# A change to a kernel

A Trainium2 kernel in raw Bass. Each change is traced through the code before it is run; then its result is given, and at the end why.

## The inputs

From the reference program:

~~~python
kernel_name = 'mk_flamingo_gated_d1_seqx_r2_3d3e7c'
~~~

The reference program's inputs, by name, type and shape:

~~~text
x: float32 [8, 224, 1024]
ctx_2048: float32 [8, 750, 1024]
g_xattn: float32 [1]
g_ffn: float32 [1]
L0_xattn_Wq: float32 [1024, 1024]
L0_xattn_Wk: float32 [1024, 1024]
L0_xattn_Wv: float32 [1024, 1024]
L0_ffn_w1: float32 [2816, 1024]
L0_ffn_w2: float32 [2816, 1024]
L0_ffn_w3: float32 [1024, 2816]
~~~

## The kernel

This version passes the check below. Parts that the changes do not touch are left out, as marked.

~~~python
from contextlib import ExitStack
import concourse.bass as bass
from concourse import mybir
ALU = mybir.AluOpType
ACT = mybir.ActivationFunctionType
AX_X = mybir.AxisListType.X
F32 = mybir.dt.float32
F32R = mybir.dt.float32r
F16 = mybir.dt.float16
BF16 = mybir.dt.bfloat16
P = 128
B, S, D = 8, 224, 1024
# ... lines 13 to 15 left out
KC = D // P
TOK = B * S
NT = TOK // P
KT, KW = 6, 125
G, HG = 4, 8
GC = HG * DH
U = G * B
# ... lines 23 to 37 left out
FJ = F // P
BLK = 7
HD = D // 2
CW = TOK // 4
NSP = 2 * FJ
# ... lines 43 to 53 left out
def wait(eng, sem, n):
    if not isinstance(n, int) or n > 0:
        eng.wait_ge(sem, n)
def flamingo_kernel(nc, x_d, ctx_d, wq_d, wkv_d, wffn_d, gates_d, out_d):
# ... lines 58 to 62 left out
    top = ExitStack()
    def sem(name):
        return top.enter_context(nc.semaphore(name))
    def sb(scope, name, shape, dt):
        return scope.enter_context(nc.sbuf_tensor(name, shape, dt))
    with top:
# ... lines 69 to 94 left out
        wsc = sb(top, "wsc", [P, G], F32)
        winv = sb(top, "winv", [P, G], F32)
        keps = sb(top, "keps", [P, G, NC], F32)
        unsc = sb(top, "unsc", [P, G, B], F32)
        cst = sb(top, "cst", [P, 2, 6], F32)
        cag = sb(top, "cag", [P, 2, 2], F32)
        cve = sb(top, "cve", [P, 1], F32)
        crs = sb(top, "crs", [P, 2, 1], F32)
        ps = top.enter_context(nc.psum_tensor("ps", [P, 8, 512], F32))
        def bank(b, dt=F32):
            v = ps[:, b, :]
            return v if dt == F32 else v.bitcast(dt)
        wkraw_scope = ExitStack()
# ... lines 108 to 133 left out
        qnat = sb(pa, "qnat", [P, 2, 16, 4, DH], F16)
# ... lines 135 to 142 left out
        pb = ExitStack()
# ... lines 144 to 146 left out
        qT = sb(pb, "qT", [P, 2, HG, S], F16)
        pf = sb(pb, "pf", [P, 6, 2 * S], F32)
        phi = sb(pb, "phi", [P, 6, 2, QW], F16)
        plo = sb(pb, "plo", [P, 6, 2, QW], F16)
        ksq = sb(pb, "ksq", [P, HG, DH], F32)
        khat = sb(pb, "khat", [P, HG, DH], F32)
        knat = sb(pb, "knat", [P, 2, HG, 4, DH], F16)
        kss = sb(pb, "kss", [P, HG], F32)
        kms = sb(pb, "kms", [P, HG], F32)
        krs = sb(pb, "krs", [P, HG], F32)
        gbuf = sb(pb, "gbuf", [P, D], F32)
        pb.close()
        ab.close()
        pc = ExitStack()
        xT = [sb(pc, "xT0", [P, 2, BLK, 4, CW], F16)]
        wraw = [None, sb(pc, "wraw1", [P, 2, D], F32)]
        sb(pc, "pc_unused", [P, HB + FJ * D + FJ * 2 * MP - 2 * BLK * 4 * CW - 4 * D], F16)
        wraw[0] = sb(pc, "wraw0", [P, 2, D], F32)
        wneg = sb(pc, "wneg", [P, D], BF16)
# ... lines 166 to 178 stand in the diff
        hid0 = sb(pd, "hid0", [P, FJ, 2, MP], F16)
        hraw = sb(pd, "hraw", [P, FJ // 2, MP], F32)
        hid = (hid0, sb(pd, "hid1", [P, FJ, 2, MP], F16))
        x1b = sb(pd, "x1b", [P, 2, D], F32)
# ... lines 183 to 195 left out
        q_saved = [sem(f"q_saved{i}") for i in range(2)]
# ... lines 197 to 204 left out
        kt_in = [sem(f"kt_in{i}") for i in range(2)]; knat_clear = sem("knat_clear")
        pad_ready = sem("pad_ready")
        gw_in = sem("gw_in")
        chi_ready = sem("chi_ready"); clo_ready = sem("clo_ready"); kv_ready = sem("kv_ready")
        ksq_ready = sem("ksq_ready"); kss_ready = sem("kss_ready"); kms_ready = sem("kms_ready")
# ... lines 210 to 220 left out
        stage_in = [sem(f"stage_in{i}") for i in range(3)]
        lmv_ready = sem("lmv_ready"); lve_ready = sem("lve_ready")
# ... lines 223 to 238 stand in the diff
        y_ready = sem("y_ready"); ob_ready = sem("ob_ready")
        out_saved = [sem(f"out_saved{i}") for i in range(2)]
        def tiles_of_x(eng, step):
            for i in range(NT):
# ... lines 243 to 250 left out
        def attends(k, r, lag):
            return (k >= 2 or (k == 1 and r >= lag)) and k <= U or (k == U + 1 and r < lag)
        def behind(k, t, n):
            if k == 0:
# ... lines 255 to 262 stand in the diff
            rows = ca[0:LT, (2 * b + q % 2) % 4, :]
            return rows[:, HD:D] if q == 3 else rows
        def pair_width(q):
            return HD if q == 3 else D
# ... lines 267 to 270 left out
        def splits(u, t):
            if u == 0 and t < KT - 1:
                return [t + 1]
            if u % G == G - 1 and u < U - 1:
                return [(u // G + 1) * KT + t]
# ... lines 276 to 287 stand in the diff
            return 4 * n + which
        def tail_step(k, r):
            return (k - U) * NQ + r if k >= U else -1
# ... lines 291 to 310 left out
        def phase_b_over(eng):
            eng.wait_ge(pv_done, NQ * U)
            eng.wait_ge(o_ready, 8 * U)
        block = top.enter_context(nc.Block())
        @block.sync
        def _(sp):
# ... lines 317 to 327 left out
            def save_q(h):
                i, c = h // 2, h % 2
                sp.wait_ge(qlo_ready, h + 1)
                sp.dma_start(q_d[i * P:i * P + P, 16 * c:16 * c + 16, :, :].rearrange("t h a d -> t (h a d)"),
                             qnat[:, c, :, :, :].rearrange("p h a d -> p (h a d)")).then_inc(q_saved[c], 16)
# ... lines 333 to 338 left out
            def step_a(i, par, last):
                if i == NT - 1:
                    sp.wait_ge(xT_ready, NT)
# ... lines 342 to 355 left out
            sp.wait_ge(q_ready, 2 * NT)
            load_ctx(2)
            save_q(2 * NT - 1)
            load_ctx(3)
            load_ctx(4)
            load_ctx(5)
# ... lines 362 to 369 stand in the diff
                b, qt = i // 2, i % 2
                wait(sp, cnl_ready, 4 * (b - 1))
# ... lines 372 to 374 left out
            def x1_save(i):
                t0 = LT * i
                sp.wait_ge(att_ready, (G * (i // 2) + G - 1) * 2 + i % 2 + 1)
                sp.dma_start(x1_d[t0:t0 + LT, :], ca[0:LT, i % 4, :]).then_inc(x1_saved[i % 4], 16)
            def cn_save(ld):
                w = pair_width(ld % 4)
                sp.wait_ge(cnl_ready, ld + 1)
                sp.dma_start(cn_d[ld // 4, ld % 4, :, :, 0:w], cn[0:LT, :, 0:w]).then_inc(cn_saved, 16)
            def turn_x(ld, parts=(0, 1)):
                b, q = ld // 4, ld % 4
                n = pair_width(q) // HD
                cols = slice(b % (B // 2) * LT, b % (B // 2) * LT + LT)
                sp.wait_ge(cn_saved, 16 * (ld + 1))
                for part in parts:
                    sp.dma_start_transpose(
                        xT[b // (B // 2)][:, part, 2 * q:2 * q + n, :, cols].rearrange("p m k t -> p (m k) t"),
                        cn_d[b, q, :, part, 0:n * HD]).then_inc(xt_in[b], 16)
            def turn_k(v, tt):
                T = v * KT + tt
                sp.wait_ge(klo_ready, T + 1)
                if tt == 0 and v >= 2:
# ... lines 396 to 401 stand in the diff
            def load_qT(u, par, b, g):
                if u >= 2:
                    sp.wait_ge(s_ready, (u - 1) * NQ)
                sp.dma_start_transpose(qT[:, par, :, :], q_d[b * S:b * S + S, HG * g:HG * g + HG, :, :].rearrange(
                    "t h a d -> t (h a d)")).then_inc(q_in[par], 16)
            def unit_b(u, par, k, b, g):
                if projects(k):
# ... lines 409 to 416 left out
                    else:
# ... lines 418 to 423 left out
                        if u == 2:
                            sp.wait_ge(wklo_ready, KC * G)
                            x_load(0)
                            x_load(1)
                        turn_k(u - 1, 4)
# ... lines 429 to 434 stand in the diff
                            cn_save(4 * b - 4)
                        load_gates(gates_of_unit[0])
                        if g == G - 1 and b < B - 1:
                            load_ctx((b + 1) * KT + 4)
                        turn_k(u, 0)
# ... lines 440 to 468 stand in the diff
                    sp.wait_ge(kv_ready, KT * U)
                    load_w(0)
# ... lines 471 to 487 stand in the diff
                wait(sp, hlo2_ready, 2 * m + ch)
                sp.dma_start(hraw[:, :, :], hid_d[:, FJ // 2 * ch:FJ // 2 * ch + FJ // 2, m * MP:m * MP + MP]).then_inc(hraw_in, 16)
            def save_w12(j):
                sp.wait_ge(wquant_ready, 2 * j + 2)
                sp.dma_start(w12_d[j, :, :, :], w12q[:, j % 2, :, :, :].rearrange("p m k n -> p m (k n)")
                             ).then_inc(w12_saved[j % 2], 16)
            def load_w12(j):
                sp.wait_ge(h_ready, product(FJ + j - 2, P4))
                sp.wait_ge(t_ready, combo(FJ + j - 2, T4))
                sp.dma_start(w12q[:, j % 2, :, :, :].rearrange("p m k n -> p m (k n)"), w12_d[j, :, :, :]
                             ).then_inc(w12_in[j % 2], 16)
            def load_w3(j):
                wait(sp, w3_ready, j - 1)
                sp.dma_start(wraw[0][:, j % 2, :], wffn_d[FJ + j // 2, :, j % 2, :]).then_inc(w3_in[j % 2], 16)
# ... lines 502 to 521 stand in the diff
                sp.wait_ge(w12_saved[i], 8 * FJ)
            load_w12(0)
            for half in range(2):
                save_hid(FJ - 1, half)
            load_w12(1)
            for n in range(FJ, NSP):
# ... lines 528 to 534 left out
                if n == EARLY_SPLIT[0] - 2:
                    for i in range(2):
                        sp.wait_ge(hid_saved[i], 16 * FJ)
                    sp.wait_ge(wquant_ready, 2 * FJ)
# ... lines 539 to 543 left out
            for i in range(2):
                sp.wait_ge(hid_saved[i], 16 * NSP)
# ... lines 546 to 552 left out
            sp.wait_ge(h_ready, product(NSP - 1, P4))
# ... lines 554 to 574 left out
        def _(pool):
# ... lines 576 to 658 left out
            def ln_rstd(i):
# ... lines 660 to 662 left out
                pool.tensor_tensor(cve[0:LT, :], cag[0:LT, s, 1:2], lneps[0:LT, :], ALU.add).then_inc(lve_ready, 1)
# ... lines 664 to 670 left out
            def ln_combine(b, n):
# ... lines 672 to 675 left out
                if n == 0:
                    pool.tensor_tensor(e[:, lo], e[:, lo], o[:, lo], ALU.subtract).then_inc(comb_ready, 1)
                    pool.wait_ge(comb_ready, 4 * b + 1)
                    pool.tensor_tensor(o[:, lo], o[:, lo], o[:, hi], ALU.add).then_inc(comb_ready, 1)
                else:
                    pool.tensor_tensor(o[:, hi], o[:, hi], e[:, lo], ALU.subtract).then_inc(comb_ready, 1)
                    pool.wait_ge(comb_ready, 4 * b + 3)
                    pool.tensor_tensor(e[:, hi], e[:, hi], o[:, hi], ALU.subtract).then_inc(comb_ready, 1)
            def unit_b(u, par, k, b, g):
                for t in range(KT):
# ... lines 686 to 695 left out
                    if w_late(u) and t == W_B_SUM[u] + 1:
# ... lines 697 to 712 stand in the diff
                    q = LATE_LOW.index(n)
                    ln_low(B - 1, q)
                    if q < 2:
                        ln_combine(B - 1, q)
        @block.scalar
        def _(act):
# ... lines 719 to 726 left out
            for n in range(2 * KC):
                kc, cols = n % KC, slice(512 * (n // KC), 512 * (n // KC) + 512)
                act.wait_ge(wq_in[kc], 16 * (n // KC + 1))
                act.activation(wqhi[:, kc, cols], wqraw[:, kc, :], ACT.Copy).then_inc(wqhi_ready, 1)
# ... lines 731 to 746 left out
            def ctx_high(n):
                act.wait_ge(ctx_in[n % 3], 16 * (n // 3 + 1))
                if n >= RING:
                    act.wait_ge(kv_ready, last_use(n - RING))
                act.activation(cpair[:, n % RING, 0, :, 0:KW], craw[:, n % 3, :, :], ACT.Copy,
                               scale=csc[:, n:n + 1]).then_inc(chi_ready, 1)
            def half(h, c):
# ... lines 754 to 758 left out
            def half_high(h, c):
                act.wait_ge(qhat_ready, h + 1)
                wait(act, q_saved[c], 16 * (h // 2))
# ... lines 762 to 794 left out
            def unit_b(u, par, k, b, g):
                for r in range(NQ):
                    t, j = r // 4, r % 4
                    Tb = u * KT + (t - 1)
# ... lines 799 to 822 left out
                    if j == 3 and behind(k, t, 1):
                        act.wait_ge(khat_ready, Tb + 1)
                        if Tb == 0:
                            act.wait_ge(knat_clear, 1)
                        wait(act, kt_in[Tb % 2], 16 * (Tb // 2))
                        act.activation(knat[0:KW, pt, :, 0::2, :], khat[0:KW, :, :].unsqueeze(2).to_broadcast([KW, HG, 2, DH]),
                                       ACT.Copy).then_inc(khi_ready, 1)
# ... lines 830 to 834 left out
                    if (r - OLAG) % 6 == 0 and attends(k, r, OLAG):
# ... lines 836 to 838 left out
                        if w == 0:
                            wait(act, att_ready, (u - 2) * 2)
                            if k == 1:
                                act.wait_ge(wssq_ready, WQ * G)
                        for qt in range(2):
                            c0 = 2 * VW * qt
                            act.activation(oraw[0:LT, op, qt, 2 * pr:2 * pr + 2, :],
                                           bank(6 + pr % 2)[0:LT, c0:c0 + 2 * VW].rearrange(
                                               "p (h d) -> p h d", d=VW), ACT.Copy).then_inc(o_ready, 1)
# ... lines 848 to 866 left out
                    if j == 3:
                        for bb, q in ln_at(u, t, LN_HIGH):
                            ln_high(bb, q)
# ... lines 870 to 884 stand in the diff
                if m == 0 and ch == 0:
                    act.wait_ge(h_ready, product(FJ - 1, P4))
                if m == 1 and ch == 0:
                    act.wait_ge(h_ready, product(NSP - 1, P4))
                    act.wait_ge(t_ready, combo(NSP - 1, T4))
                    act.wait_ge(w3_ready, FJ)
# ... lines 891 to 912 stand in the diff
        @block.vector
        def _(dve):
# ... lines 915 to 922 left out
            def x_norm2(i, par):
                dve.wait_ge(xrs_ready, i + 1)
                wait(dve, xT_ready, i)
                dve.tensor_scalar(xn[:, :], xraw[:, par, :], bag[:, par, 0:1], xrs[:, par, :], ALU.subtract,
                                  ALU.mult).then_inc(xn_ready, 1)
            def x_low(i, par):
                dve.wait_ge(xhi_ready, i + 1)
                dve.tensor_tensor(xlo[:, par, :], ps[:, 0:2, :].rearrange("p b n -> p (b n)"),
                                  xhi[:, par, :].bitcast(F32), ALU.subtract).then_inc(xlo_ready, 1)
# ... lines 932 to 935 left out
            for n in range(2 * KC):
# ... lines 937 to 940 left out
                dve.tensor_tensor(wqlo[:, kc, cols], wqraw[:, kc, :], wqhi[:, kc, cols].bitcast(F32),
                                  ALU.subtract).then_inc(wqlo_ready, 1)
# ... lines 943 to 948 left out
            def w_norm(g, sums):
                dve.wait_ge(wsum_ready, g + 1)
                dve.tensor_reduce(wsum[:, g:g + 1], sums, AX_X, ALU.add).then_inc(wfr_step, 1)
# ... lines 952 to 954 left out
            def w_tables(g):
                dve.wait_ge(wsc_ready, g + 1)
                dve.scalar_tensor_tensor(out=winv[:, g:g + 1], in0=wfr[:, g:g + 1], scalar=1.0 / V_UNIT,
                                         in1=wsc[:, g:g + 1], op0=ALU.mult, op1=ALU.mult).then_inc(wtab_step, 1)
# ... lines 959 to 963 left out
            def ctx_norms(n):
                dve.wait_ge(csum_ready, n + 1)
                dve.tensor_scalar(cfr[:, CB * n:CB * n + CB], bank(5)[:, 256 + CB * n:256 + CB * n + CB], SQ_MIN, SQ_UNIT,
                                  ALU.max, ALU.mult).then_inc(cfr_ready, 1)
            def ctx_tables(n):
# ... lines 969 to 978 left out
                dve.scalar_tensor_tensor(out=by_batch(cvf), in0=by_batch(cinv), scalar=V_UNIT,
                                         in1=cmin[:, bs].unsqueeze(2).to_broadcast([P, 2, KT]),
                                         op0=ALU.mult, op1=ALU.mult).then_inc(ctab_step, 1)
            def ctx_low(n):
# ... lines 983 to 985 left out
                dve.scalar_tensor_tensor(out=cpair[:, n % RING, 1, :, 0:KW], in0=craw[:, n % 3, :, :],
                                         scalar=csc[:, n:n + 1], in1=cpair[:, n % RING, 0, :, 0:KW],
                                         op0=ALU.mult, op1=ALU.subtract).then_inc(clo_ready, 1)
            def half_sums(h):
                dve.wait_ge(qsq_ready, h + 1)
                wait(dve, qrs_ready, h)
                dve.tensor_reduce(qss[:, :], qsq[:, :, :], AX_X, ALU.add).then_inc(qss_ready, 1)
            def half_norm(h, c):
                dve.wait_ge(qrs_ready, h + 1)
                wait(dve, qlo_ready, h)
                dve.scalar_tensor_tensor(out=qhat[:, :, :], in0=bank(q_bank(h)).rearrange("p (h d) -> p h d", d=DH),
                                         scalar=ROOT, in1=qrs[:, :].unsqueeze(2).to_broadcast([P, 16, DH]),
                                         op0=ALU.mult, op1=ALU.mult).then_inc(qhat_ready, 1)
# ... lines 999 to 1035 left out
            dve.memset(val[:, :, :, :, 2 * DH:VW], 1.0).then_inc(v3_ready, 1)
            ctx_tables(NC // CB - 1)
# ... lines 1038 to 1046 stand in the diff
                wait(dve, lmv_ready, i)
                for c in range(2):
# ... lines 1049 to 1057 left out
            def ternary(dst, src, m, done):
                count = sum(quantised.values())
                wait(dve, wquant_ready, quantised["w12"])
                wait(dve, w3_ready, quantised["w3"])
                dve.tensor_scalar(wneg[:, :], src, thr[:, 2, m:m + 1], None, ALU.is_lt).then_inc(wneg_ready, 1)
                dve.wait_ge(wneg_ready, count + 1)
                dve.scalar_tensor_tensor(out=dst, in0=src, scalar=thr[:, 1, m:m + 1], in1=wneg[:, :],
                                         op0=ALU.is_gt, op1=ALU.subtract).then_inc(done, 1)
            quantised = {"w12": 0, "w3": 0}
# ... lines 1067 to 1078 stand in the diff
                if j == 0:
                    dve.wait_ge(h_ready, product(FJ - 1, P4))
                ternary(w3q[:, j, :], wraw[0][:, j % 2, :], 2, w3_ready)
                quantised["w3"] += 1
            def combos(n):
                w, t = w12q[:, n % 2, :, :, :], wT[:, n % 2, :, :, :]
                if n < FJ:
                    dve.wait_ge(wquant_ready, 2 * n + 2)
                else:
                    dve.wait_ge(w12_in[n % 2], 16 * ((n - FJ) // 2 + 1))
                if n >= 2:
# ... lines 1090 to 1098 stand in the diff
                dve.wait_ge(gsum_ready, 2 * WPAIRS)
                dve.tensor_reduce(gmat[:, :], gsum[:, :].rearrange("p (m n) -> p m n", m=3), AX_X, ALU.add
                                  ).then_inc(gmat_ready, 1)
            def thresholds():
# ... lines 1103 to 1106 left out
                dve.tensor_scalar(thr[:, 1, :], thr[:, 0, :], 0.5, None, ALU.mult).then_inc(thr_step, 1)
                dve.tensor_scalar(thr[:, 2, :], thr[:, 0, :], -0.5, None, ALU.mult).then_inc(thr_step, 1)
                dve.wait_ge(thr_step, 3)
            def unit_b(u, par, k, b, g):
                for r in range(NQ):
                    t, j = r // 4, r % 4
                    Tb = u * KT + (t - 1)
# ... lines 1114 to 1126 left out
                    if j == 0 and behind(k, t, 2):
                        dve.wait_ge(khi_ready, Tb)
                        dve.tensor_tensor(knat[0:KW, 1 - pt, :, 1::2, :],
                                          khat[0:KW, :, :].unsqueeze(2).to_broadcast([KW, HG, 2, DH]),
                                          knat[0:KW, 1 - pt, :, 0::2, :], ALU.subtract).then_inc(klo_ready, 1)
                    if j == 0 and behind(k, t, 1):
# ... lines 1133 to 1138 stand in the diff
                                                 in0=bank(pt)[0:KW, GC:2 * GC].rearrange("p (h d) -> p h d", d=DH),
                                                 scalar=cvf[0:KW, nb:nb + 1],
                                                 in1=val[0:KW, vp, vt, :, DH:2 * DH], op0=ALU.mult, op1=ALU.subtract
# ... lines 1142 to 1145 left out
                    if j == 2 and behind(k, t, 1):
                        dve.wait_ge(krs_ready, Tb + 1)
                        wait(dve, klo_ready, Tb)
                        dve.scalar_tensor_tensor(
                            out=khat[0:KW, :, :], in0=bank(pt)[0:KW, 0:GC].rearrange("p (h d) -> p h d", d=DH),
                            scalar=ROOT, in1=krs[0:KW, :].unsqueeze(2).to_broadcast([KW, HG, DH]),
                            op0=ALU.mult, op1=ALU.mult).then_inc(khat_ready, 1)
# ... lines 1153 to 1163 left out
                    if attends(k, r, SHIFT + 1):
                        e = r - SHIFT - 1
                        dve.wait_ge(phi_ready, (u - 1) * NQ + e + 1)
                        dve.tensor_tensor(plo[0:KW, e % 6, :, 0:S],
                                          pf[0:KW, e % 6, :].rearrange("p (t n) -> p t n", t=2),
                                          phi[0:KW, e % 6, :, 0:S], ALU.subtract).then_inc(plo_ready, 1)
# ... lines 1170 to 1178 left out
            def hidden_low(m, ch):
                rows = slice(FJ // 2 * ch, FJ // 2 * ch + FJ // 2)
# ... lines 1181 to 1227 stand in the diff
                for tt in range(2):
                    dve.wait_ge(y_ready, m * 2 + tt + 1)
# ... lines 1230 to 1232 left out
                    b0 = 4 * par + 2 * tt
                    dve.scalar_tensor_tensor(out=ob[:, tt, :], in0=ps[:, b0:b0 + 2, :].rearrange("p b n -> p (b n)"),
                                             scalar=tanhs[:, 1:2], in1=x1b[:, tt, :], op0=ALU.mult,
                                             op1=ALU.add).then_inc(ob_ready, 1)
# ... lines 1237 to 1242 left out
        def _(pe):
# ... lines 1244 to 1284 left out
            def block_product(n, bk, blk, weights, first):
                x = xT[n // FJ]
                for kc in range(4):
                    for part in range(2):
                        mm = pe.matmul(bank(4 * (n % 2) + bk)[:, 0:CW], weights[:, kc, :], x[:, part, blk, kc, :],
                                       start=(first and kc == 0 and part == 0), stop=(kc == 3 and part == 1),
                                       skip_group_check=not first)
                mm.then_inc(h_ready, 1)
            def superpiece(n):
                w, t = w12q[:, n % 2, :, :, :], wT[:, n % 2, :, :, :]
                if n < FJ:
                    pe.wait_ge(wquant_ready, 2 * n + 1)
                else:
                    pe.wait_ge(w12_in[n % 2], 16 * ((n - FJ) // 2 + 1))
# ... lines 1299 to 1324 stand in the diff
                    T = u * KT + t
                    pt = (par * KT + t) % 2
                    if k == U and r == 7:
                        pe.wait_ge(gmat_ready, 1)
                        pe.wait_ge(khat_ready, KT * U)
                        pe.wait_ge(v3_ready, KT * U + 1)
                        pe.matmul(bank(0)[:, 0:3], ones[:, :], gmat[:, :], start=True, stop=True
                                  ).then_inc(gall_ready, 1)
                    if projects(k):
# ... lines 1334 to 1346 left out
                        if j == 3:
                            mm.then_inc(kv_ready, 1)
                    if attends(k, r, SHIFT):
# ... lines 1350 to 1353 left out
                        if e in (0, 2):
                            v = u - 1 if e >= 0 else u - 2
                            for i in range(2):
                                pe.wait_ge(kt_in[i], 16 * (KT // 2 * v + 2 + e // 2))
# ... lines 1358 to 1367 left out
                    if attends(k, r, SHIFT + LAG):
# ... lines 1369 to 1375 left out
                        if e == 0:
                            pe.wait_ge(v3_ready, u * KT + 1)
# ... lines 1378 to 1397 left out
            pe.wait_ge(p_ready, U * NQ)
            pe.wait_ge(khat_ready, KT * U)
            pe.wait_ge(v3_ready, KT * U + 1)
            pe.wait_ge(thr_step, 3)
# ... lines 1402 to 1408 stand in the diff
                    if not first:
                        pe.wait_ge(ob_ready, m * 2 + tt - 3)
                    for c in range(2):
                        for j in range(FJ):
                            for part in range(2):
                                mm = pe.matmul(bank(4 * par + 2 * tt + c),
                                               hid[par][:, j, part, P * tt:P * tt + P],
                                               w3q[:, j, 512 * c:512 * c + 512],
# ... lines 1417 to 1424 stand in the diff
                result(pair * 2 + 1, 1, False)
                result(pair * 2 + 2, 0, False)
def kernel(x, ctx_2048, g_xattn, g_ffn, L0_xattn_Wq, L0_xattn_Wk, L0_xattn_Wv, L0_ffn_w1, L0_ffn_w2, L0_ffn_w3):
# ... lines 1428 to 1434 left out
    w12 = [np.asarray(w).reshape(FJ, P, KC, P).transpose(0, 3, 2, 1).reshape(FJ, P, D)
# ... lines 1436 to 1452 left out
~~~

## The check

Each version is built for the chip and then run in the instruction-level simulator with its race detector on. The run must end, and the outputs must be finite and agree with the reference within bounds. A version can fail by a data race, a semaphore race, a deadlock, NaN or inf, wrong values, a read of memory that it has not written, or a refusal by the build. The simulator fills memory that was never written with NaN and refuses most reads of bytes that still belong to an earlier tile. The race detector takes semaphore waits and drains, with what follows from them, as order. Queue order serves between TensorE's matmuls and transposes, except in the row-tile case below; on another engine it does not order a compute instruction's write after an earlier compute instruction's read, whatever the distance. It also counts as data races, when nothing orders them, two engines on one PSUM bank and 32-partition quadrant, reads included; two matmuls from different row tiles of one tiling mode into one bank and quadrant; and two Pool instructions in which different Q7 cores both read or both write the same 16 partitions, the cores being counted from each operand's start partition. A wait on an engine's compute instruction covers its earlier compute instructions. Most reads of SBUF or PSUM bytes last written under another tensor's name are refused, padding included.

## Change 1, to the kernel above

~~~diff
--- before.py
+++ after.py
@@ -166,13 +166,11 @@
         w12q = sb(pc, "w12q", [P, 2, 2, KC, P], BF16)
         wT = sb(pc, "wT", [P, 2, 4, 4, P], BF16)
         xT.append(sb(pc, "xT1", [P, 2, BLK, 4, CW], F16))
-        prod = sb(pc, "prod", [P, 2, 3, CW], F32)
-        u2 = sb(pc, "u2", [P, 2, CW], F32)
-        s57 = sb(pc, "s57", [P, CW], F32)
-        c21 = sb(pc, "c21", [P, CW], F32)
-        c22 = sb(pc, "c22", [P, CW], F32)
+        kept = sb(pc, "kept", [P, 2, 4, CW], F32)
+        c11 = sb(pc, "c11", [P, 2, CW], F32)
         sg = sb(pc, "sg", [P, 2, CW], F32)
         hf = sb(pc, "hf", [P, 2, 2, CW], F32)
+        wraw.append(sb(pc, "wraw2", [P, 2, D], F32))
         pc.close()
         pd = ExitStack()
         w3q = sb(pd, "w3q", [P, FJ, D], BF16)
@@ -223,16 +221,16 @@
         lrs_ready = sem("lrs_ready"); cn_ready = sem("cn_ready"); cnh_ready = sem("cnh_ready")
         cnl_ready = sem("cnl_ready"); comb_ready = sem("comb_ready"); cnT_ready = sem("cnT_ready")
         xnTa_ready = sem("xnTa_ready"); xnTd_ready = sem("xnTd_ready")
-        w_in = [sem(f"w_in{i}") for i in range(2)]
+        w_in = [sem(f"w_in{i}") for i in range(3)]
         wneg_ready = sem("wneg_ready"); wquant_ready = sem("wquant_ready")
         w12_saved = [sem(f"w12_saved{i}") for i in range(2)]
         w12_in = [sem(f"w12_in{i}") for i in range(2)]
         w3_in = [sem(f"w3_in{i}") for i in range(2)]; w3_ready = sem("w3_ready")
         xt_in = [sem(f"xt_in{i}") for i in range(B)]; hraw_in = sem("hraw_in"); hlo2_ready = sem("hlo2_ready"); hhi2_ready = sem("hhi2_ready")
-        t_ready = sem("t_ready"); prod_copied = sem("prod_copied"); s57_ready = sem("s57_ready")
-        u2_ready = sem("u2_ready"); c12_ready = sem("c12_ready"); c21_ready = sem("c21_ready"); c22_ready = sem("c22_ready")
-        h_ready = sem("h_ready"); sg_ready = sem("sg_ready"); hf_ready = sem("hf_ready")
-        hh_ready = sem("hh_ready"); hl_ready = sem("hl_ready")
+        t_ready = sem("t_ready"); kept_ready = sem("kept_ready")
+        c11_ready = sem("c11_ready"); c12_ready = sem("c12_ready"); c22_ready = sem("c22_ready")
+        h_ready = sem("h_ready")
+        sg_ready = [sem(f"sg_ready{i}") for i in range(2)]; hf_ready = [sem(f"hf_ready{i}") for i in range(2)]
         hid_saved = [sem(f"hid_saved{i}") for i in range(2)]
         hid_in = [sem(f"hid_in{i}") for i in range(2)]
         x1_in = [sem(f"x1_in{i}") for i in range(2)]
@@ -255,8 +253,8 @@
                 return t >= n
             return k < U or (k == U and t < n)
         LN_STATS, LN_RSTD, LN_NORM = (4, 5), (5, 6), (6, 7)
-        LN_HIGH, LN_LOW = (6, 9, 13, 15), (7, 11, 14, 17)
-        LN_COMB = (8, 12)
+        LN_HIGH, LN_LOW = (6, 9, 18, 20), (7, 10, 19, 21)
+        LN_COMB = (8, 11)
         def ln_at(u, t, times):
             return [(b, n) for b in range(B - 1) for n, at in enumerate(times) if (G * b + G + 1) * KT + at == u * KT + t]
         def block_pair(b, q):
@@ -276,12 +274,12 @@
             return []
         LATE_STATS, LATE_NORM, LATE_LOW = (0, 1), (2, 3), (4, 5, 6, 7)
         EARLY_SPLIT = (FJ + 8, FJ + 12)
-        def x_early(u, part):
-            if u == U - 1:
-                return {0: range(0, 4), 1: range(4, 8), 2: range(8, 12)}[part]
-            return range(12, 16) if u == U else ()
-        P1, P5, P7, P6, P2, P3, P4 = range(1, 8)
-        T1, T3, T2, T4 = range(1, 5)
+        X_EARLY = {U - 3: ((0, 0), (1, 0)), U - 2: ((2, 0), (3, 0), (0, 1)), U - 1: ((1, 1), (2, 1))}
+        def x_early(u, slot):
+            return [(4 * slot + q, part) for q, part in X_EARLY.get(u, ())]
+        P1, P5, P6, P3, P7, P2, P4 = range(1, 8)
+        T1, T2, T3, T4 = range(1, 5)
+        KEPT = ((P1, 0), (P5, 1), (P6, 0), (P7, 0))
         def product(n, which):
             return 7 * n + which
         def combo(n, which):
@@ -362,8 +360,8 @@
             for c in range(2):
                 sp.wait_ge(q_saved[c], 16 * NT)
             def load_w(j):
-                s = j % 2
-                wait(sp, wquant_ready, 2 * (j - 1))
+                s = j % 3
+                wait(sp, wquant_ready, 2 * (j - 2))
                 for m in range(2):
                     sp.dma_start(wraw[s][:, m, :], wffn_d[m * (FJ // 2) + j // 2, :, j % 2, :]).then_inc(w_in[s], 16)
             def x_load(i):
@@ -396,6 +394,9 @@
                     sp.wait_ge(s_ready, (v - 1) * NQ)
                 sp.dma_start_transpose(kst[:, v % 2, :, P * tt:P * tt + P],
                                        knat[:, T % 2, :, :, :].rearrange("p h a d -> p (h a d)")).then_inc(kt_in[T % 2], 16)
+            def early_rows(u, slot):
+                for ld, part in x_early(u, slot):
+                    turn_x(ld, (part,))
             def load_gates(m):
                 wait(sp, gsum_ready, m)
                 sp.dma_start(gbuf[:, :], wffn_d[m // 2, :, m % 2, :]).then_inc(gw_in, 16)
@@ -429,6 +430,9 @@
                         if g == G - 1 and b < B - 1:
                             load_ctx((b + 1) * KT + 3)
                         turn_k(u - 1, 5)
+                        if u in X_EARLY:
+                            sp.wait_ge(kv_ready, KT * u)
+                        early_rows(u, 0)
                         if u == 1:
                             load_w_kv(3)
                         if g == 2 and b >= 1:
@@ -440,29 +444,24 @@
                         load_qT(u, par, b, g)
                         if g == G - 1 and b < B - 1:
                             load_ctx((b + 1) * KT + 5)
-                        if g == G - 1 and b >= 1:
-                            cn_save(4 * b - 2)
-                        if u == U - 1:
-                            sp.wait_ge(kv_ready, KT * (U - 1))
-                        for ld in x_early(u, 0):
-                            turn_x(ld, (0, 1) if ld % 4 < 3 else (0,))
+                        early_rows(u, 1)
                         turn_k(u, 1)
-                        for ld in x_early(u, 1):
-                            turn_x(ld, (0, 1) if ld % 4 < 3 else (0,))
                         for m in gates_of_unit[1:-1]:
                             load_gates(m)
+                        early_rows(u, 2)
+                        if g == 0 and b >= 2:
+                            cn_save(4 * b - 6)
                         turn_k(u, 2)
                         load_gates(gates_of_unit[-1])
-                        for ld in x_early(u, 2):
-                            turn_x(ld, (0, 1) if ld % 4 < 3 else (0,))
+                        early_rows(u, 3)
                         if g == 1 and b >= 1:
                             x1_save(2 * b - 2)
                             x1_save(2 * b - 1)
                         turn_k(u, 3)
                         if g == 2 and b >= 1:
                             cn_save(4 * b - 3)
-                        if g == G - 1 and b >= 1:
-                            cn_save(4 * b - 1)
+                        if g == 0 and b >= 2:
+                            cn_save(4 * b - 5)
                 if k == U:
                     turn_k(U - 1, 4)
                     turn_k(U - 1, 5)
@@ -471,17 +470,18 @@
                     for bb in range(B // 2):
                         turn_x(4 * bb + 3, (1,))
                     load_w(1)
-                    for ld in x_early(U, 0):
-                        turn_x(ld, (0, 1) if ld % 4 < 3 else (0,))
+                    cn_save(4 * B - 6)
+                    cn_save(4 * B - 5)
             for u in range(U):
                 unit_b(u, u % 2, min(u, 2), u // G, u % G)
             unit_b(U, 0, U, None, None)
             phase_b_over(sp)
+            load_w(2)
             x1_save(NL - 2)
             x1_save(NL - 1)
             def save_hid(n, half):
                 c, j = n // FJ, n % FJ
-                sp.wait_ge(hf_ready, 2 * n + half + 1)
+                sp.wait_ge(hf_ready[half], n + 1)
                 sp.dma_start(hid_d[:, j, :].rearrange("p (b h r) -> p b h r", h=2, r=LT)[:, 4 * c:4 * c + 4, half, :],
                              hf[:, n % 2, half, :].rearrange("p (b r) -> p b r", r=LT)).then_inc(hid_saved[n % 2], 16)
             def load_hraw(m, ch):
@@ -502,20 +502,20 @@
             save_w12(0)
             later = list(range(2 * B, 4 * B - 4))
             for n in range(FJ):
+                if n + 3 < FJ:
+                    load_w(n + 3)
                 if n:
                     for half in range(2):
                         save_hid(n - 1, half)
                 if n + 1 < FJ:
                     save_w12(n + 1)
-                if n + 2 < FJ:
-                    load_w(n + 2)
                 if n - 1 in LATE_LOW:
                     cn_save(4 * B - 4 + LATE_LOW.index(n - 1))
                     later.append(4 * B - 4 + LATE_LOW.index(n - 1))
                 if later:
                     turn_x(later.pop(0))
             assert not later
-            sp.wait_ge(wquant_ready, 2 * FJ - 2)
+            sp.wait_ge(wquant_ready, 2 * FJ)
             for j in range(2):
                 load_w3(j)
             for i in range(2):
@@ -697,16 +697,7 @@
                         w_scale(w_late(u))
             pool.wait_ge(tanh_ready, 1)
             units(pool, unit_b)
-            def superpiece(n):
-                pool.wait_ge(prod_copied, 3 * n + 3)
-                wait(pool, c22_ready, n)
-                pool.tensor_tensor(s57[:, :], prod[:, n % 2, 1, :], prod[:, n % 2, 2, :], ALU.add).then_inc(s57_ready, 1)
-                pool.wait_ge(u2_ready, n + 1)
-                pool.wait_ge(s57_ready, n + 1)
-                wait(pool, hf_ready, 2 * n)
-                pool.tensor_tensor(c22[:, :], u2[:, n % 2, :], s57[:, :], ALU.add).then_inc(c22_ready, 1)
             for n in range(NSP):
-                superpiece(n)
                 if n in LATE_STATS:
                     ln_rstd(NL - 2 + LATE_STATS.index(n))
                 if n in LATE_LOW:
@@ -870,15 +861,13 @@
             units(act, unit_b)
             phase_b_over(act)
             def gate(n, half):
-                b0 = 4 * (n % 2)
+                wait(act, hf_ready[half], n)
                 if half == 0:
-                    act.wait_ge(h_ready, product(n, P2))
-                    wait(act, hf_ready, 2 * n - 1)
+                    act.wait_ge(c11_ready, n + 1)
                 else:
-                    act.wait_ge(c21_ready, n + 1)
-                    wait(act, hf_ready, 2 * n)
-                act.activation(sg[:, half, :], bank(b0)[:, 0:CW] if half == 0 else c21[:, :], ACT.Sigmoid
-                               ).then_inc(sg_ready, 1)
+                    act.wait_ge(h_ready, product(n, P4))
+                act.activation(sg[:, half, :], c11[:, n % 2, :] if half == 0 else bank(4 * (n % 2))[:, 0:CW], ACT.Sigmoid
+                               ).then_inc(sg_ready[half], 1)
             def hidden_high(m, ch):
                 rows = slice(FJ // 2 * ch, FJ // 2 * ch + FJ // 2)
                 act.wait_ge(hraw_in, 16 * (2 * m + ch + 1))
@@ -891,22 +880,23 @@
                 if m >= 2:
                     act.wait_ge(y_ready, 2 * m - 2)
                 act.activation(hid[m % 2][:, rows, 0, :], hraw[:, :, :], ACT.Copy).then_inc(hhi2_ready, 1)
-            def keep_product(n, i):
-                act.wait_ge(h_ready, product(n, (P1, P5, P7)[i]))
+            def keep(n, i):
+                act.wait_ge(h_ready, product(n, KEPT[i][0]))
                 if n >= 2:
-                    act.wait_ge(u2_ready, n - 1)
-                    act.wait_ge(s57_ready, n - 1)
-                act.activation(prod[:, n % 2, i, :], bank(4 * (n % 2) + i)[:, 0:CW], ACT.Copy).then_inc(prod_copied, 1)
+                    act.wait_ge((c11_ready, c22_ready, c12_ready, c22_ready)[i], n - 1)
+                act.activation(kept[:, n % 2, i, :], bank(4 * (n % 2) + KEPT[i][1])[:, 0:CW], ACT.Copy).then_inc(kept_ready, 1)
             for n in range(NSP):
-                keep_product(n, 0)
-                keep_product(n, 1)
-                keep_product(n, 2)
-                gate(n, 0)
+                keep(n, 0)
+                if n:
+                    gate(n - 1, 0)
+                for i in range(1, 4):
+                    keep(n, i)
                 gate(n, 1)
                 if n in LATE_LOW:
                     ln_high(B - 1, LATE_LOW.index(n))
                 if n in EARLY_SPLIT:
                     hidden_high(0, EARLY_SPLIT.index(n))
+            gate(NSP - 1, 0)
             for m in range(1, NM):
                 for ch in range(2):
                     hidden_high(m, ch)
@@ -1038,9 +1028,10 @@
             dve.wait_ge(tanh_ready, 1)
             dve.wait_ge(ctab_step, 5 * (NC // CB))
             w_tables(0)
-            for c in range(2):
-                dve.wait_ge(q_saved[c], 16 * NT)
-            dve.memset(knat[:, :, :, :, :], 0.0).then_inc(knat_clear, 1)
+            def clear_knat():
+                for c in range(2):
+                    dve.wait_ge(q_saved[c], 16 * NT)
+                dve.memset(knat[:, :, :, :, :], 0.0).then_inc(knat_clear, 1)
             def ln_stats(i):
                 x1 = ca[0:LT, i % 4, :]
                 dve.wait_ge(att_ready, (G * (i // 2) + G - 1) * 2 + i % 2 + 1)
@@ -1067,12 +1058,12 @@
             def quantise(j, m):
                 s = j % 2
                 if m == 0:
-                    dve.wait_ge(w_in[s], 32 * (j // 2 + 1))
+                    dve.wait_ge(w_in[j % 3], 32 * (j // 3 + 1))
                     wait(dve, w12_saved[s], 16 * (j // 2))
                     if j >= 2:
                         dve.wait_ge(h_ready, product(j - 2, P4))
                         dve.wait_ge(t_ready, combo(j - 2, T4))
-                ternary(w12q[:, s, m, :, :].rearrange("p k n -> p (k n)"), wraw[s][:, m, :], m, wquant_ready)
+                ternary(w12q[:, s, m, :, :].rearrange("p k n -> p (k n)"), wraw[j % 3][:, m, :], m, wquant_ready)
                 quantised["w12"] += 1
             def quantise_w3(j):
                 dve.wait_ge(w3_in[j % 2], 16 * (j // 2 + 1))
@@ -1090,9 +1081,9 @@
                     dve.wait_ge(h_ready, product(n - 2, P4))
                 w11, w21, w12, w22 = w[:, 0, 0:4, :], w[:, 0, 4:8, :], w[:, 1, 0:4, :], w[:, 1, 4:8, :]
                 dve.tensor_tensor(t[:, 0, :, :], w12, w11, ALU.subtract).then_inc(t_ready, 1)
-                dve.tensor_tensor(t[:, 1, :, :], w22, w12, ALU.subtract).then_inc(t_ready, 1)
                 dve.wait_ge(t_ready, combo(n, T1))
                 dve.tensor_tensor(t[:, 2, :, :], w22, t[:, 0, :, :], ALU.subtract).then_inc(t_ready, 1)
+                dve.tensor_tensor(t[:, 1, :, :], w22, w12, ALU.subtract).then_inc(t_ready, 1)
                 dve.wait_ge(t_ready, combo(n, T2))
                 dve.tensor_tensor(t[:, 3, :, :], w21, t[:, 2, :, :], ALU.subtract).then_inc(t_ready, 1)
             def weight_sums():
@@ -1133,6 +1124,8 @@
                         dve.wait_ge(ksq_ready, Tb + 1)
                         wait(dve, krs_ready, Tb)
                         dve.tensor_reduce(kss[0:KW, :], ksq[0:KW, :, :], AX_X, ALU.add).then_inc(kss_ready, 1)
+                        if Tb == 0:
+                            clear_knat()
                     if j == (2 if t == 1 else 1) and behind(k, t, 1):
                         dve.wait_ge(v1_ready, Tb + 1)
                         dve.scalar_tensor_tensor(out=val[0:KW, vp, vt, :, 0:DH],
@@ -1181,47 +1174,47 @@
                 dve.wait_ge(hhi2_ready, 2 * m + ch + 1)
                 dve.tensor_tensor(hid[m % 2][:, rows, 1, :], hraw[:, :, :], hid[m % 2][:, rows, 0, :], ALU.subtract
                                   ).then_inc(hlo2_ready, 1)
-            def second_half(n):
-                dve.wait_ge(sg_ready, 2 * n + 2)
-                dve.wait_ge(c22_ready, n + 1)
+            def gated(n, half):
+                dve.wait_ge(sg_ready[half], n + 1)
+                dve.wait_ge((c12_ready, c22_ready)[half], n + 1)
+                dve.tensor_tensor(hf[:, n % 2, half, :], hf[:, n % 2, half, :], sg[:, half, :], ALU.mult
+                                  ).then_inc(hf_ready[half], 1)
+            def sums(n):
+                b0 = 4 * (n % 2)
+                dve.wait_ge(h_ready, product(n, P3))
+                dve.wait_ge(kept_ready, 4 * n + 3)
                 if n >= 2:
                     dve.wait_ge(hid_saved[n % 2], 32 * (n // 2))
-                dve.tensor_tensor(hf[:, n % 2, 1, :], c22[:, :], sg[:, 1, :], ALU.mult).then_inc(hf_ready, 1)
+                dve.tensor_tensor(hf[:, n % 2, 0, :], bank(b0 + 1)[:, 0:CW], kept[:, n % 2, 2, :], ALU.add
+                                  ).then_inc(c12_ready, 1)
+                dve.wait_ge(kept_ready, 4 * n + 4)
+                dve.tensor_tensor(hf[:, n % 2, 1, :], kept[:, n % 2, 3, :], kept[:, n % 2, 1, :], ALU.add
+                                  ).then_inc(c22_ready, 1)
+                dve.wait_ge(h_ready, product(n, P2))
+                wait(dve, sg_ready[0], n - 1)
+                dve.tensor_tensor(c11[:, n % 2, :], bank(b0 + 2)[:, 0:CW], kept[:, n % 2, 0, :], ALU.add
+                                  ).then_inc(c11_ready, 1)
             for n in range(NSP):
-                b0 = 4 * (n % 2)
-                if n:
-                    second_half(n - 1)
                 if n + 1 < FJ:
                     quantise(n + 1, 0)
+                if n:
+                    for half in range(2):
+                        gated(n - 1, half)
+                if n + 1 < FJ:
                     quantise(n + 1, 1)
                 if n >= FJ:
                     quantise_w3(n - FJ)
-                dve.wait_ge(h_ready, product(n, P6))
-                dve.wait_ge(prod_copied, 3 * n + 1)
-                if n >= 2:
-                    dve.wait_ge(c22_ready, n - 1)
-                dve.tensor_tensor(u2[:, n % 2, :], bank(b0 + 3)[:, 0:CW], prod[:, n % 2, 0, :], ALU.add
-                                  ).then_inc(u2_ready, 1)
                 if n + 1 < NSP:
                     combos(n + 1)
-                dve.wait_ge(h_ready, product(n, P3))
-                dve.wait_ge(u2_ready, n + 1)
-                if n >= 2:
-                    dve.wait_ge(hid_saved[n % 2], 32 * (n // 2))
-                dve.tensor_tensor(hf[:, n % 2, 0, :], bank(b0 + 1)[:, 0:CW], u2[:, n % 2, :], ALU.add).then_inc(c12_ready, 1)
-                dve.wait_ge(sg_ready, 2 * n + 1)
-                dve.wait_ge(c12_ready, n + 1)
-                dve.tensor_tensor(hf[:, n % 2, 0, :], hf[:, n % 2, 0, :], sg[:, 0, :], ALU.mult).then_inc(hf_ready, 1)
-                dve.wait_ge(h_ready, product(n, P4))
-                wait(dve, sg_ready, 2 * n)
-                dve.tensor_tensor(c21[:, :], bank(b0 + 2)[:, 0:CW], u2[:, n % 2, :], ALU.add).then_inc(c21_ready, 1)
+                sums(n)
                 if n in LATE_STATS:
                     ln_stats(NL - 2 + LATE_STATS.index(n))
                 if n in LATE_NORM:
                     ln_norm(NL - 2 + LATE_NORM.index(n))
                 if n in EARLY_SPLIT:
                     hidden_low(0, EARLY_SPLIT.index(n))
-            second_half(NSP - 1)
+            for half in range(2):
+                gated(NSP - 1, half)
             for ch in range(2):
                 hidden_low(1, ch)
             def result(m, par, first):
@@ -1299,26 +1292,26 @@
                 if n % FJ == 0:
                     for bb in range(n // FJ * (B // 2), n // FJ * (B // 2) + B // 2):
                         pe.wait_ge(xt_in[bb], 16 * 8)
-                wait(pe, sg_ready, 2 * (n - 2) + 1)
+                wait(pe, sg_ready[1], n - 1)
                 block_product(n, 0, 0, w[:, 0, 0:4, :], True)
                 pe.wait_ge(t_ready, combo(n, T1))
                 wait(pe, c12_ready, n - 1)
                 block_product(n, 1, 2, t[:, 0, :, :], True)
-                pe.wait_ge(t_ready, combo(n, T3))
-                wait(pe, c21_ready, n - 1)
-                block_product(n, 2, 4, t[:, 1, :, :], True)
                 pe.wait_ge(t_ready, combo(n, T2))
-                wait(pe, u2_ready, n - 1)
-                block_product(n, 3, 6, t[:, 2, :, :], True)
-                pe.wait_ge(prod_copied, 3 * n + 1)
-                block_product(n, 0, 1, w[:, 0, 4:8, :], False)
-                pe.wait_ge(prod_copied, 3 * n + 2)
+                pe.wait_ge(kept_ready, 4 * n + 1)
+                block_product(n, 0, 6, t[:, 2, :, :], False)
                 if n < FJ:
                     pe.wait_ge(wquant_ready, 2 * n + 2)
+                pe.wait_ge(kept_ready, 4 * n + 2)
                 block_product(n, 1, 5, w[:, 1, 4:8, :], False)
-                pe.wait_ge(prod_copied, 3 * n + 3)
+                pe.wait_ge(t_ready, combo(n, T3))
+                pe.wait_ge(kept_ready, 4 * n + 3)
+                block_product(n, 0, 4, t[:, 1, :, :], False)
+                wait(pe, c11_ready, n - 1)
+                block_product(n, 2, 1, w[:, 0, 4:8, :], True)
                 pe.wait_ge(t_ready, combo(n, T4))
-                block_product(n, 2, 3, t[:, 3, :, :], False)
+                pe.wait_ge(kept_ready, 4 * n + 4)
+                block_product(n, 0, 3, t[:, 3, :, :], False)
             def unit_b(u, par, k, b, g):
                 for r in range(NQ):
                     t, j = r // 4, r % 4
@@ -1402,7 +1395,8 @@
             for n in range(NSP):
                 superpiece(n)
             pe.wait_ge(w3_ready, FJ)
-            pe.wait_ge(c21_ready, NSP - 1)
+            for s in (c11_ready, c12_ready, sg_ready[1]):
+                pe.wait_ge(s, NSP - 1)
             def result(m, par, first):
                 pe.wait_ge(hlo2_ready, 2 * m + 2)
                 for tt in range(2):
@@ -1417,8 +1411,8 @@
                                                start=(j == 0 and part == 0), stop=(j == FJ - 1 and part == 1))
                     mm.then_inc(y_ready, 1)
             result(0, 0, True)
-            pe.wait_ge(c21_ready, NSP)
-            pe.wait_ge(sg_ready, 2 * NSP)
+            for s in (c11_ready, c12_ready, sg_ready[1]):
+                pe.wait_ge(s, NSP)
             result(1, 1, True)
             result(2, 0, False)
             for pair in range(1, NM // 2):
~~~

### Trace

1. The hunks in order.
- Scope `pc`: `prod,u2,s57,c21,c22` give way to `kept` [P,2,4,CW], `c11` [P,2,CW], and `wraw2` at the end.
- Semaphores: three `w_in`; new `kept_ready`, `c11_ready`; `sg_ready`, `hf_ready` per half.
- `LN_HIGH/LN_LOW/LN_COMB` retimed.
- `X_EARLY`, new `x_early`; new product and combo order; `KEPT`.
- `load_w` on three slots; `early_rows`; moved `cn_save`; `load_w(2)` after `phase_b_over`.
- `save_hid` waits per half; loop loads `n+3`; `load_w3` after `2*FJ`.
- Pool `superpiece` removed.
- ACT `gate`, `keep` rewritten.
- DVE: `clear_knat` moved; `quantise` on `j % 3`; combos reordered; `gated`, `sums`.
- PE: products in banks 0, 1, 2 of each group of four; tail waits.

2. Space. CW = 1792/4 = 448, 1792 B per fp32 row. Old rows 6+2+1+1+1 = 11, new 8+2 = 10; `wraw2` adds 8192 B. Net growth 6400 B in `pc`. The total needs lines left out. Whether `wraw2` overlaps bytes of `ca` or `cn` still live in the FFN phase depends on their allocation, which is left out. Its first write follows `phase_b_over(sp)`.

3. Arithmetic. Bank 0 holds P1, then P1+P6, then +P7, then +P4. `kept` holds P1, P5, U2=P1+P6, U2+P7. Old: c11=P1+P2, c21=U2+P7+P4, c12=P5+P3+U2, c22=U2+P5+P7. New: `c11` = bank2(P2)+kept0; bank 0 final = c21; hf0 = bank1(P5+P3)+kept2; hf1 = kept3+kept1. Operand pairs match the old ones: blk 6 with t[2], blk 5 with w22, blk 4 with t[1], blk 1 with w21, blk 3 with t[3]. The issue order P1,P5,P6,P3,P7,P2,P4 equals the numbering, and the combos now increment as t0,t2,t1,t3 = T1,T2,T3,T4. Only P1, P5, P2 carry `start`, each in its own bank, so no open group loses its bits. Values agree.

4. PSUM banks within superpiece n. PE rewrites bank 0 after `kept_ready` 4n+1, 4n+3, 4n+4, which are ACT's copies 0, 2, 3; bank 1 after 4n+2. DVE reads bank 1 after P3 and `kept_ready` 4n+3, covering ACT's bank 1 read. Bank 2 is read by DVE only after P2. Reuse of the banks of n-2: bank 0 by `sg_ready[1]` n-1, bank 1 by `c12_ready`, bank 2 by `c11_ready`. Each reader is covered.

5. SBUF reuse. `keep(n,0)` waits `c11_ready` n-1, the reader of kept0 at n-2; i=1,3 wait `c22_ready`, i=2 `c12_ready`. `sg[:,half]` is rewritten after `hf_ready[half] >= n`. `c11[n%2]` is rewritten after `sg_ready[0] >= n-1`. `hf[n%2]` half 0 waits `hid_saved` 32*(n//2), both saves of n-2; half 1 comes later behind that same wait. Can a later save meet that count? Saves of n wait `hf_ready` n+1, which follows `sums(n)`, so no.

6. Deadlock? ACT trip n: keep(n,0) needs P1(n); gate(n-1,0) needs `c11_ready` n from `sums(n-1)`, needing P2(n-1) and `sg_ready[0]` n-2, all earlier. DVE trip n: `gated(n-1,0)` needs gate(n-1,0), hence P1(n), which needs `wquant_ready` 2n+1, from trip n-1. `quantise(n+1,0)` waits P4(n-1), which needs keep(n-1,3) and T4(n-1), earlier. `combos(n+1)` waits P4(n-1). SP: `load_w(n+3)` waits 2(n+1), from `quantise(n,1)`; `save_w12(n)` precedes on SP trip n-1, feeding `w12_saved` for `quantise(n+2,0)`. At n = FJ-1 on SP: `wquant_ready` 2FJ arrives on DVE trip FJ-2. `load_w12(1)` waits P4(FJ-1); `save_hid(FJ-1)` before it needs `gated(FJ-1)` on DVE trip FJ, needing P1(FJ), needing `load_w12(0)`, issued earlier, and `xt_in`. `quantise_w3(0)` and `combos(FJ+1)` come after `gated` on that trip. The tail: gate(NSP-1,0) follows `hidden_high(0,·)` and precedes `hidden_high(1,0)`; `gated(NSP-1)` precedes `hidden_low(1)`. No cycle appears.

7. `wraw` ring. Slot j%3 is reloaded after 2(j-2) = 2(j-3)+2, both quantisations of j-3. `w_in` count 32*(j//3+1) needs both DMAs; the next load on that slot waits the quantisation. `load_w3` writes `wraw[0]` after all 2FJ quantisations. Closed.

8. `clear_knat`. It runs on DVE at k=0, t=1, j=0 after the `kss` reduce. ACT at j=3 waits `khat_ready` then `knat_clear`; `khat` is written at j=2, after the memset in DVE order. `q_saved` comes from `save_q`, needing only `qlo_ready`. `turn_k` reads `knat` after `klo_ready`, which follows `khi_ready`, which follows `knat_clear`. Ordered.

9. Layer-norm retiming. For batch b, pairs 2 and 3 run at 18 to 21 steps past unit 4b+5: unit 4b+8, t = 0..3. That unit has g=0 and batch index b+2, so `cn_save(4b'-6)` = 4b+2 and 4b+3 match. For b=6 the unit is 32 = U; whether the engines run `ln_at` at k == U rests on `units` and left-out lines; SP saves 26 and 27 in the `k == U` part, consistent with it. The single `cn` buffer: q=1 is saved in unit 4b+6 after `turn_k(u,3)`, low at step 10 (t=4); q=2 is written at step 18. The waits in `ln_high` are left out. `x_load` of batch b+2 waits `cnl_ready` 4(b+1), reached in unit 4b+8; the point where it is called is left out. `cn_saved` order stays 4b, 4b+1, 4b+2, 4b+3, 4b+4.

10. Early turns. u=29: (q0,p0),(q1,p0); u=30: (q2,p0),(q3,p0),(q0,p1); u=31: (q1,p1),(q2,p1), each for slots 0..3 = batches 0..3; (q3,p1) at k == U. That is 8 DMAs per batch, matching `xt_in` 16*8. `cn_saved` up to ld 15 was issued in unit 20. The old code wrote `xT0` only after `kv_ready >= KT*(U-1)`; the new one writes after `KT*u`, from u=29. `xT0` is first in `pc` and aliases phase-B memory. Part 0 blocks 0-3 are bytes 0..14336, blocks 4-6 to 25088, part 1 blocks 0-1 to 32256, blocks 2-5 to 46592, block 6 to 50176. The pieces grow in address with u, as if following weight groups g = 0, 1, 2 of the last batch: unit 28 (g0) is done at 29·KT, g1 at 30·KT, g2 at 31·KT. With 16384 B per group the ends 14336, 32256, 46592 lie below 16384, 32768, 49152, and block 6 of part 1 crosses 49152 and goes after `kv_ready` KT*U. The old schedule, up to 46592 after 31·KT, fits the same bound. The aliased tensor's declaration is left out.

11. Late layer norm. Pool lost its `superpiece` waits (`prod_copied`, `u2_ready`, `hf_ready`), which paced `ln_rstd`, `ln_low`, `ln_combine` of the last batch. The printed `ln_combine` has its own `comb_ready` waits; the rest of those functions' waits are left out. ACT `ln_high(B-1,·)` still follows gate(n,1), blocking until its inputs exist; DVE `ln_stats`, `ln_norm` at n = 0..3 come before n = 4..7.

12. Legality. Each DVE add takes one PSUM input at most; Pool touches no PSUM; ACT copies are fp32 into SBUF. `result(0)` uses banks 0-3 after the NSP-1 waits, which cover superpiece NSP-2 (even, banks 0-2); `result(1)` uses banks 4-7 after the NSP waits. Bank 3 is idle.

13. Weighing. No printed line shows a certain fault. The open risks sit in unseen code: space, the aliasing of `wraw2`, Pool pacing, and `x_load` placement. The riskiest new access is the early transpose into `xT0` at u=29, closed by `sp.wait_ge(kv_ready, KT * u)` with byte bounds that fit. The forecast is a pass.

Verdict before the run: it passes the check (chance of passing: 66 in 100).

### Result

The version failed with a data race.

~~~text
RaceCondition: Single-core race (core 0)
WRITE(kss) without proper synchronization with prior op READ(qnat) that updates q_saved0 to 224, but this WRITE only waited on q_saved0 >= 208. The prior op is SDMA packets on HWDGE queue of SP (qSPDynamicHW) engines 0,1,2,3,4,5,6,7,8,9,10,11,12,13,14,15 (#109 on engine 0).
Prior Instruction I-254 :  SP DMACopy wait:S[qlo_ready]>=27 out=[dt.float16@q_stacked_set+6815744:[[4096, 128], [1, 2048]]] in=[dt.float16@qnat_set:[[4096, 128], [1, 2048]]] queue=qSPDynamicHW mode=Copy oob_is_err=True cce_op=AluOpType.bypass single_packet=False ant_dge_precooked=True  update:S[q_saved0]+=16
Current Instruction I-12923 : DVE TensorReduce wait:S[ksq_ready]>=1 out=[dt.float32@kss_set:[[8, 125], [1, 8]]] in=[dt.float32@ksq_set:[[256, 125], [32, 8], [1, 32]]] op=AluOpType.add axis=AxisListType.X  update:S[kss_ready]++1
~~~

## Trying a fix

The message names the DVE reduce into `kss` (I-12923) against the SP copy out of `qnat` (I-254). That copy waits for `qlo_ready` 27, so it is `save_q(26)`, and raises `q_saved0` to 224 = 16 * NT. The reduce is ordered only behind 208, which is what `half_high` asks at h = 26. `qnat` is in scope `pa`, and `kss` in `pb` likely takes over its bytes. Before the change, DVE waited for both `q_saved` at 16 * NT ahead of `unit_b`, which ordered every later DVE write too. Change 1 moved those waits with the memset into `clear_knat`, called after the first reduce; step 8 of the trace looked only at `knat`. The waits must precede the reduce: `kss_ready` then passes the order on to `kms` and `krs`. The memset can stay where the change put it.

~~~diff
--- before.py
+++ after.py
@@ -1030,6 +1030,4 @@
             w_tables(0)
             def clear_knat():
-                for c in range(2):
-                    dve.wait_ge(q_saved[c], 16 * NT)
                 dve.memset(knat[:, :, :, :, :], 0.0).then_inc(knat_clear, 1)
             def ln_stats(i):
@@ -1122,4 +1120,7 @@
                                           knat[0:KW, 1 - pt, :, 0::2, :], ALU.subtract).then_inc(klo_ready, 1)
                     if j == 0 and behind(k, t, 1):
+                        if Tb == 0:
+                            for c in range(2):
+                                dve.wait_ge(q_saved[c], 16 * NT)
                         dve.wait_ge(ksq_ready, Tb + 1)
                         wait(dve, krs_ready, Tb)
~~~

Both waits stand before the first write of `kss`, and `khat` and the memset follow in DVE order behind them. No deadlock comes of it: SP issues the last save, `save_q(2 * NT - 1)`, ahead of `load_ctx(3)` and of its `unit_b` calls, and the save waits for `qlo_ready`, which DVE raises before its own `unit_b`. The patch takes no space. The main risk is a second fault that the early stop hid: the bytes under `wraw2`, the early transposes into `xT0`, or the later layer norm against `x_load`, all resting on left-out lines. Chance of passing: 66 in 100.

The patched version passed the check.

The run confirms that the two `q_saved` waits, placed before the first reduce, suffice in the simulator; the patched version was not run on a chip. The patch cures the fault: the missing order is supplied and the memset stays late. The message names `q_saved0` alone; whether the reduce also needs the wait on `q_saved1` was not run. Calling change 1's `clear_knat()`, with its waits, ahead of the reduce would also supply the order (not run). The message itself shows the shared bytes that the try calls likely. That 208 reaches DVE through `half_high` is inferred. The other hunks were not run singly.

## Why change 1 failed

The rule that decides the case: bytes that a DMA reads may be rewritten by a compute engine only once semaphore waits or drains, with what follows from them, put the rewrite after the DMA's completion. The check demands a wait, and the Trainium skill's "DMA: Bandwidth & Descriptors" names the completion semaphore as the ordering an author has.

On a chip the order is missing too: a save still in flight would carry `kss` bytes into `q_d` (not run).

The trace in hindsight. Step 8 stopped too early: its order for `knat` holds, but it did not check `kss`. It recorded "It runs on DVE at k=0, t=1, j=0 after the `kss` reduce", and closed with "Ordered." It assumed that the two `q_saved` waits guarded only the memset. They stood before every `unit_b` instruction of DVE, so each write now ahead of them needed its own check.

The printed code pointed there. A wait on `q_saved` before clearing `knat` suggests that `pb` reuses bytes of `qnat`, and `kss` is declared directly after `knat` in `pb`. The reduce's printed waits are `ksq_ready` and, at Tb = 0, a skipped `krs_ready`; neither names a save.

Step 13's list of open risks leaves this one out, and its forecast of a pass was wrong. Its riskiest access, the early `xT0` transpose, stands unchanged in the patched version. The counts in steps 2, 9 and 10 recount correctly, though step 10's 16384 B per group was a guess.

To carry over. When a change moves a block holding a wait to a later point in an engine's stream, list every read and write that now precedes the wait. For tensors in a scope that reuses an earlier scope's bytes, check that each first write still follows the full completion count of every DMA that reads the old tensor's bytes there.
